# A change to a kernel

A Trainium2 kernel in raw Bass. Each change is traced through the code before it is run; then its result is given, and at the end why.

## The inputs

From the reference program:

~~~python
kernel_name = 'mk_decoder_postln_d1_seqx_r8_2ddfc9'
~~~

The reference program's inputs, by name, type and shape:

~~~text
x: float32 [16, 128, 256]
ctx_2048: float32 [16, 128, 256]
mask_Bx1xSxS_fk0: float32 [16, 1, 128, 128]
L0_attn_Wqkv: float32 [768, 256]
L0_attn_bqkv: float32 [768]
L0_attn_Wo: float32 [256, 256]
L0_attn_bo: float32 [256]
L0_xattn_Wq: float32 [256, 256]
L0_xattn_Wk: float32 [256, 256]
L0_xattn_Wv: float32 [256, 256]
L0_xattn_Wo: float32 [256, 256]
L0_xattn_gate: float32 [1, 32, 1, 1]
L0_ffn_wq: float32 [256, 2048]
L0_ffn_bq: float32 [2048]
L0_ffn_wk: float32 [256, 2048]
L0_ffn_bk: float32 [2048]
L0_ffn_wv: float32 [256, 2048]
L0_ffn_bv: float32 [2048]
L0_ffn_wo: float32 [2048, 256]
L0_ffn_bo: float32 [256]
L0_ffn_ln1_w: float32 [256]
L0_ffn_ln1_b: float32 [256]
L0_ffn_ln2_w: float32 [256]
L0_ffn_ln2_b: float32 [256]
L0_ffn_w_gate: float32 [256, 4]
L0_ffn_we1: float32 [4, 256, 256]
L0_ffn_be1: float32 [4, 256]
L0_ffn_we2: float32 [4, 256, 256]
L0_ffn_be2: float32 [4, 256]
~~~

## The kernel

This version passes the check below. Parts that the changes do not touch are left out, as marked.

~~~python
from contextlib import ExitStack
import numpy as np
import concourse.bass as bass
from concourse import mybir
F32 = mybir.dt.float32
F32R = mybir.dt.float32r
BF16 = mybir.dt.bfloat16
ALU = mybir.AluOpType
ACT = mybir.ActivationFunctionType
AX = mybir.AxisListType
EPS = 1e-5
VIA = {False: lambda t, i: False, True: lambda t, i: False}
FMAX = 3.4028234663852886e38
NB, S, D = 16, 128, 256
PAIRS_Q = [0, 0, 0, 1, 1, 2]
PAIRS_K = [0, 1, 2, 0, 1, 0]
class Lane:
    def __init__(self):
        self.todo, self.cur, self.rest = [], None, 0
    def busy(self):
        return self.cur is not None or len(self.todo) > 0
    def tick(self, force=False):
        self.rest -= 1
        if self.rest > 0 and not force:
            return
        while self.cur is not None or self.todo:
            if self.cur is None:
                self.cur = self.todo.pop(0)()
            r = next(self.cur, 0)
            if r:
                self.rest = r
                return
            self.cur = None
class Prog:
    def __init__(self, nc, ctx):
        self.nc, self.ctx = nc, ctx
        self.q = {e: [] for e in ("pe", "dve", "act", "pool", "sp")}
        self.sems, self.count, self.seen = {}, {}, {}
    def sem(self, name):
        if name not in self.sems:
            self.sems[name] = self.ctx.enter_context(self.nc.semaphore(name))
            self.count[name] = 0
        return self.sems[name]
    def wait(self, eng, toks):
        for t in toks:
            if t is None:
                continue
            name, v = t
            if self.seen.get((eng, name), 0) < v:
                self.seen[(eng, name)] = v
                s = self.sem(name)
                self.q[eng].append(lambda e, s=s, v=v: e.wait_ge(s, v))
    def op(self, eng, fn, waits=(), inc=None, by=1):
        self.wait(eng, waits)
        if inc is None:
            self.q[eng].append(fn)
            return None
        s = self.sem(inc)
        self.count[inc] += by
        self.q[eng].append(lambda e: fn(e).then_inc(s, by))
        return (inc, self.count[inc])
    def dma(self, out, in_, waits, inc, eng="sp"):
        return self.op(eng, lambda e: e.dma_start(out, in_), waits, inc, 16)
    def emit(self):
        with self.nc.Block() as block:
            def run(name):
                def body(e):
                    for f in self.q[name]:
                        f(e)
                return body
            block.sync(run("sp"))
            block.gpsimd(run("pool"))
            block.scalar(run("act"))
            block.vector(run("dve"))
            block.tensor(run("pe"))
def mm3(P, out, lh, ll, rh, rl, waits, start, stop, inc=None, skip=False):
    tok = None
    for n, (a, b) in enumerate(((lh, rh), (lh, rl), (ll, rh))):
        tok = P.op("pe", lambda e, a=a, b=b, n=n: e.matmul(
            out, a, b, start=start and n == 0, stop=stop and n == 2, skip_group_check=skip),
            waits if n == 0 else (), inc if n == 2 else None)
    return tok
def program(nc, I, out, phases=4, nchunks=8):
    ctx = ExitStack()
    P = Prog(nc, ctx)
    def sb(name, shape, dt=F32, st=ctx):
        return st.enter_context(nc.sbuf_tensor(name, shape, dt))
    bank = [ctx.enter_context(nc.psum_tensor(f"bank{k}", [128, 512], F32)) for k in range(8)]
    free = [() for _ in range(8)]
    X = sb("X", [128, NB, D])
# ... lines 91 to 97 left out
    ve = sb("ve", [128, 8])
    rstd = sb("rstd", [128, 8])
    loads = [P.dma(ident[:, :], I["c_ident"], (), "ld_c"),
             P.dma(causal[:, :], I["c_causal"], (), "ld_c"),
             P.dma(causalT[:, :], I["c_causalT"], (), "ld_c")]
    t_c = loads[-1]
    xv = I["x"].rearrange("b p d -> p b d")
    t_x = [P.dma(X[:, 2 * c:2 * c + 2, :], xv[:, 2 * c:2 * c + 2, :], (), f"ld_x{c}") for c in range(8)]
    t_idb = P.op("dve", lambda e: e.tensor_copy(identb[:, :], ident[:, :]), [t_c], "k_dve")
    t_half = P.op("dve", lambda e: e.memset(mhalf[:, :], -0.5), (), "k_dve")
    xdone = {b: (t_x[b // 2],) for b in range(NB)}
    ln_n = [0]
    ln_free = [() for _ in range(8)]
    z_free = [()]
    def layernorm(src, srcw, dst, dstw, name):
        k = ln_n[0] % 8
        ln_n[0] += 1
        t = P.op("dve", lambda e: e.bn_stats(stat[:, k, :], src), [*srcw, *ln_free[k]], "ln_dve")
        t = P.op("dve", lambda e: e.bn_aggr(mv[:, k, :], stat[:, k, :]), [t], "ln_dve")
        t = P.op("dve", lambda e: e.tensor_scalar(ve[:, k:k + 1], mv[:, k, 1:2], EPS, None, ALU.add), [t], "ln_dve")
        t = P.op("pool", lambda e: e.tensor_tensor(rstd[:, k:k + 1], ve[:, k:k + 1], mhalf[:, 0:1], ALU.pow),
                 [t, t_half], "ln_pool")
        def last():
            t2 = P.op("dve", lambda e: e.tensor_scalar(dst, src, mv[:, k, 0:1], rstd[:, k:k + 1],
                                                       ALU.subtract, ALU.mult), [t, *dstw], name)
            ln_free[k] = (t2,)
            return t2
        return last
    st_ab = ExitStack()
    STK = sb("stk", [128, 320, 128], BF16, st_ab)
    VPOOL = sb("vpool", [128, 256, 32], F32, st_ab)
    XTh_ = [sb(f"XTh{i}", [128, 2, 256], F32R, st_ab) for i in range(2)]
    XTl_ = [sb(f"XTl{i}", [128, 2, 256], F32R, st_ab) for i in range(2)]
    ab = sb("ab", [128, 2, 256], F32, st_ab)
    tt = sb("tt", [128, 4, 256], F32, st_ab)
    y = sb("y", [128, 2, 256], F32, st_ab)
    z = sb("z", [128, D], F32, st_ab)
    PB = [sb(f"PB{i}", [128, 3, 2, 256], BF16, st_ab) for i in range(2)]
    PT = [sb(f"PT{i}", [128, 512], F32, st_ab) for i in range(3)]
    R = sb("R", [128, 256], F32, st_ab)
    ON = sb("ON", [128, 256], F32, st_ab)
    OS = sb("OS", [128, 256], F32, st_ab)
    OTh = sb("OTh", [128, 256], F32R, st_ab)
    OTl = sb("OTl", [128, 256], F32R, st_ab)
    sc = {"ab": (), "pb": [(), ()], "npb": 0, "y": (), "tt": (), "bank7": False, "ab_held": False}
    xt_free = [(), ()]
    pt_free = [() for _ in range(3)]
    smallf = {"R": (), "ON": (), "OT": (), "XB": ()}
    ahead_lane, split_lane, end_lane, shift_lane, init_lane = Lane(), Lane(), Lane(), Lane(), Lane()
    lanes = (ahead_lane, split_lane, end_lane, shift_lane, init_lane)
    xnext = {}
    pv_done = {}
    B_STACK = [(i + 3) % 5 for i in range(5)]
    B_VP = [("s", 0, 160), ("a", 0, 192), ("s", 1, 224), ("a", 1, 128), ("s", 2, 96), ("a", 2, 0), ("s", 3, 32), ("a", 3, 64)]
    def drain(which):
        while any(l.busy() for l in which):
            for l in which:
                l.tick(True)
    def small_layer(L, nd, nh, adapter, st):
        nI = nh // 8
        w = 32 // nI
        half = nd // 2
        NQ = 32 if adapter else 16
        KR = 128 if adapter else 99
        KS_ = 128 if adapter else 96
        kinds = ("s", "a") if adapter else ("s",)
        U = (2 if adapter else 1) * 2 * nI
        UU = 2 * nI
        NBUF = 5 if adapter else 10
        NVP = 4 if adapter else 10
        CH = 2
        NCH = nchunks
        nkt = 3 if adapter else 2
        tens = ("q", "k", "a")[:nkt]
        def s_(n, shape, dt=F32):
            return sb(L + "_" + n, shape, dt, st)
        Wh = s_("Wh", [128, 2, 1024], F32R)
        Wl = s_("Wl", [128, 2, 1024], F32R)
        if adapter:
            tabs = s_("tabs", [128, 3, 128])
        else:
            tabs = VPOOL[:, 224:248, :].rearrange("p (t a) b -> p t (a b)", t=6)
        if adapter:
            QS = [STK[:, 64 * j:64 * j + 32, :] for j in B_STACK]
            KS = [STK[:, 64 * j + 32:64 * j + 48, :] for j in B_STACK]
            AS = [STK[:, 64 * j + 48:64 * j + 64, :] for j in B_STACK]
            VP = {k: [None] * NVP for k in kinds}
            for k, i, o in B_VP:
                VP[k][i] = VPOOL[:, o:o + 32, :]
            Wst = [VPOOL[:, 160 + 32 * n:192 + 32 * n, :].rearrange("p a b -> p (a b)") for n in range(2)]
        else:
            QS = [STK[:, 32 * i:32 * i + 16, :] for i in range(NBUF)]
            KS = [STK[:, 32 * i + 16:32 * i + 32, :] for i in range(NBUF)]
            VP = {"s": [VPOOL[:, 16 * i:16 * i + 16, :] for i in range(NVP)]}
            AS = None
# ... lines 193 to 200 left out
        if adapter:
            CX = s_("CX", [128, 2, 256])
            MK = [s_(f"MK{i}", [128, 2, 128]) for i in range(2)]
            MT = [s_(f"MT{i}", [128, 2, 128]) for i in range(2)]
# ... lines 205 to 209 left out
        RW = {k: 3 * nd + (6 if adapter and k == "q" else 0) for k in tens}
        DR = {k: [nc.dram_tensor(f"{L}dr{k}{i}", [2, RW[k] * nh * 128], BF16, kind="Internal").ap()
                  for i in range(2)] for k in tens}
        DS = [nc.dram_tensor(f"{L}ds{i}", [len(kinds), 3 * nh, 128], BF16, kind="Internal").ap() for i in range(2)]
# ... lines 214 to 223 left out
        def split_weights():
            for n in range(2):
                ns = slice(n * 1024, n * 1024 + 1024)
                twh = P.op("act", lambda e, n=n, ns=ns: e.activation(Whf[:, ns], Wst[n], ACT.Copy), [tw], "w_act")
                twl = P.op("dve", lambda e, n=n, ns=ns: e.tensor_tensor(Wlf[:, ns], Wst[n], Whf[:, ns].bitcast(F32), ALU.subtract),
                           [twh], "w_dve")
            wtok[:] = [twh, twl]
            if adapter:
                wtok.append(P.op("act", lambda e: e.activation(tg[:, :], gt[:, :], ACT.Tanh), [tw_g], "w_act"))
# ... lines 233 to 252 left out
        def from_a(bufs):
            out_ = []
            for p in bufs:
                last = [b for b in range(2 * nchunks) if b % 10 == p]
                if last:
                    if ("A", "s", last[-1]) not in pv_done:
                        return None
                    out_.append(pv_done[("A", "s", last[-1])])
            return out_ + [wtok_a[1]]
        def init_stack(i):
            p = 2 * B_STACK[i]
            while from_a((p, p + 1)) is None:
                yield 1
            fr = from_a((p, p + 1))
            ts = [P.op("pool", lambda e, T=T: e.memset(T, 0.0), fr, "z_pool") for T in (QS[i], KS[i], AS[i])]
            yield 1
            for T, r in ((KS, 48), (AS, 51)):
                for g in (0, 64):
                    t_ones[i] = P.dma(T[i][g + r:g + r + 3, :, :], ot[0:3, :], [ts[-1]], f"ld_o{i}")
            for k in tens:
                stack_free[(k, i)] = (ts[-1],)
        def init_vp(k, i, o):
            bufs = (o // 16, o // 16 + 1) if o < 160 else ()
            while from_a(bufs) is None or (o == 224 and ("A", 2 * nchunks - 1) not in xnext):
                yield 1
            more = (*a_last["bo"], *a_last["tabs"]) if o == 224 else ()
            vp_free[(k, i)] = (P.op("pool", lambda e: e.memset(VP[k][i], 0.0), [wtok[1], *more, *from_a(bufs)], "z_pool"),)
            yield 1
# ... lines 281 to 284 left out
        def dr_sem(k, i):
            if not adapter:
                return f"dr_{k}{i}"
            p = 2 * B_STACK[i]
            return {"q": f"dr_q{p}", "k": f"dr_k{p}", "a": f"dr_q{p + 1}"}[k]
        st_ready = {}
        cx_free = [()]
        mk_free = [() for _ in range(2)]
        mask_used = {}
        v_ready, m_ready, mt_ready, c_ready = {}, {}, {}, {}
        def load_small(c):
            i = c % 2
            c_ready[c] = P.dma(CX[:, :, :], I["ctx"].rearrange("b p d -> p b d")[:, 2 * c:2 * c + 2, :],
                               cx_free[0], "ld_cx")
        def load_mask(c):
            i = c % 2
            m_ready[c] = P.dma(MK[i][:, :, :], I["mask"].rearrange("b o p k -> p (b o) k")[:, 2 * c:2 * c + 2, :],
                               mk_free[i], f"ld_mk{i}")
        def pieces(c):
            out_ = []
            i2 = c % 2
            g = 6
            xt, xt_last, t_mk = {}, {}, {}
            def transpose_in(n):
                for b in range(2):
                    src = CX[:, b, :] if n else X[:, 2 * c + b, :]
                    sw = (c_ready[c],) if n else xdone[2 * c + b]
                    for t in range(2):
                        tk = P.op("pe", lambda e, t=t, src=src, b=b: e.transpose(
                            bank[g][:, t * 256 + b * 128:t * 256 + b * 128 + 128], src[:, t * 128:t * 128 + 128], ident[:, :]),
                            [*sw, *free[g], t_c], "xt_pe" if (b, t) == (1, 1) else None)
                if n:
                    cx_free[0] = (tk,)
                    if c + 1 < NCH:
                        load_small(c + 1)
                gh = XTh[n][:, :, :].rearrange("p a b -> p (a b)")
                gl = XTl[n][:, :, :].rearrange("p a b -> p (a b)")
                yield 1
                t1 = P.op("act", lambda e: e.activation(gh, bank[g][:, :], ACT.Copy), [tk, *xt_free[n]], "xt_act")
                yield 1
                t2 = P.op("dve", lambda e: e.tensor_tensor(gl, bank[g][:, :], gh.bitcast(F32), ALU.subtract),
                          [t1, *xt_free[n]], "xt_dve")
                free[g] = (t2,)
                xt[n] = (t1, t2)
                yield 1
            def masks():
                while c >= 2 and c - 2 not in mask_used:
                    yield 1
                for b in range(2):
                    tk = P.op("pe", lambda e, b=b: e.transpose(bank[g][:, b * 128:b * 128 + 128], MK[i2][:, b, :], ident[:, :]),
                              [t_mk[0], *free[g], t_c], "mt_pe" if b else None)
                yield 1
                t1 = P.op("act", lambda e: e.activation(MT[i2][:, :, :].rearrange("p a b -> p (a b)"), bank[g][:, 0:256], ACT.Copy),
                          [tk, *mask_used.get(c - 2, ())], "mt_act")
                free[g] = (t1,)
                mt_ready[c] = (t1, t_mk[0])
            def clamp():
                mkf = MK[i2][:, :, :].rearrange("p a b -> p (a b)")
                t_mk[0] = P.op("dve", lambda e: e.tensor_scalar(mkf, mkf, -FMAX, None, ALU.max), [m_ready[c]], "mk_dve")
                yield 1
            def project(ti):
                k = tens[ti]
                n = 1 if ti == 2 else 0
                col0 = 0 if ti == 0 else 256
                for hf in range(2):
                    for t in range(2):
                        cs = slice(col0 + hf * 128, col0 + hf * 128 + 128)
                        tk = mm3(P, bank[g][:, hf * 256:hf * 256 + 256], Wh[:, t, cs], Wl[:, t, cs],
                                 XTh[n][:, t, :], XTl[n][:, t, :], [*wtok, *xt[n], *free[g]],
                                 t == 0, t == 1, "pj_pe" if (hf, t) == (1, 1) else None)
                    yield 1
                while sc["ab_held"]:
                    yield 1
                sc["ab_held"] = True
                tev = []
                for hf in range(2):
                    if adapter:
                        f = lambda e, hf=hf: e.activation(ab[:, hf, :], bank[g][:, hf * 256:hf * 256 + 256], ACT.Copy,
                                                          scale=1.0 if ti else float(1.0 / np.sqrt(8.0)))
                    else:
                        f = lambda e, hf=hf: e.activation(ab[:, hf, :], bank[g][:, hf * 256:hf * 256 + 256], ACT.Identity,
                                                          bias=bcol[:, 2 * ti + hf:2 * ti + hf + 1])
                    tev.append(P.op("act", f, [tk, *sc["ab"]] + ([] if adapter else [tw_b]), "ab_act"))
                free[g] = (tev[-1],)
                split_lane.todo.append(lambda: split(ti, k, tev[1]))
                yield 2
            def split(ti, k, te):
                pb = sc["npb"] % 2
                sc["npb"] += 1
                if ti == 2:
                    src, e2 = ab, te
                else:
                    src = y
                    v3 = lambda a: a.rearrange("p (b s) -> p b s", b=2)
                    tc = 0 if ti == 0 or adapter else 3
                    v4 = lambda a: a.rearrange("p f (b s) -> p (f b) s", b=2)
                    cosb = tabs[:, tc, :].unsqueeze(1).to_broadcast([128, 4, 128])
                    for hf in range(2):
                        sinb = tabs[:, tc + 1 + hf, :].unsqueeze(1).to_broadcast([128, 2, 128])
                        p1 = P.op("pool", lambda e, hf=hf, sinb=sinb: e.tensor_tensor(
                            v3(tt[:, hf, :]), v3(ab[:, 1 - hf, :]), sinb, ALU.mult), [te, *sc["tt"], tw_t], "rp_pool")
                    d1 = P.op("dve", lambda e: e.tensor_tensor(v4(tt[:, 2:4, :]), v4(ab[:, :, :]), cosb, ALU.mult),
                              [te, *sc["tt"], tw_t], "rp_dve")
                    sc["ab"] = (p1, d1)
                    if not adapter:
                        a_last["tabs"] = (p1, d1)
                    sc["ab_held"] = False
                    e2 = P.op("pool", lambda e: e.tensor_tensor(y[:, :, :], tt[:, 2:4, :], tt[:, 0:2, :], ALU.add),
                              [d1, p1, *sc["y"]], "rp_pool")
                    sc["tt"] = (e2,)
                    yield 2
                h1 = P.op("act", lambda e: e.activation(PB[pb][:, 0, :, :], src[:, :, :], ACT.Copy),
                          [e2, *sc["pb"][pb]], "sp_act")
                h2 = P.op("pool", lambda e: e.tensor_tensor(y[:, :, :], src[:, :, :], PB[pb][:, 0, :, :], ALU.subtract),
                          [h1, *sc["y"]], "sp_pool")
                if ti == 2:
                    sc["ab"] = (h2,)
                    sc["ab_held"] = False
                yield 2
                h3 = P.op("act", lambda e: e.activation(PB[pb][:, 1, :, :], y[:, :, :], ACT.Copy), [h2], "sp_act")
                h4 = P.op("pool", lambda e: e.tensor_tensor(PB[pb][:, 2, :, :], y[:, :, :], PB[pb][:, 1, :, :], ALU.subtract),
                          [h3], "sp_pool")
                sc["y"] = (h4,)
                yield 1
                dr = DR[k][i2]
                wv = dr[:, 0:3 * nd * nh * 128].rearrange("b (a p t) -> b p a t", a=6, p=128)
                for b in range(2):
                    twr = P.dma(wv[b], PB[pb][:, :, :, b * 128:b * 128 + 128].rearrange("p a f t -> p (a f) t"),
                                [h4], f"dw_{k}{i2}")
                sc["pb"][pb] = (twr,)
                yield 2
                rows = dr.rearrange("b (r c) -> b r c", c=nh * 128)
                for b in range(2):
                    i3 = (2 * c + b) % NBUF
                    while (k, i3) not in stack_free:
                        yield 1
                    fr = stack_free.pop((k, i3))
                    T = {"q": QS, "k": KS, "a": AS}[k][i3]
# ... lines 423 to 436 left out
            def values(n, b):
                k = kinds[n]
                bi = (2 * c + b) % NVP
                while (k, bi) not in vp_free:
                    yield 1
                fr = vp_free.pop((k, bi))
                for t in range(2):
                    xs = slice(b * 128, b * 128 + 128)
                    tk = mm3(P, bank[g][:, 0:256], XTh[n][:, t, xs], XTl[n][:, t, xs], Wh[:, t, 512:768], Wl[:, t, 512:768],
                             [*xt[n], *wtok, *free[g]], t == 0, t == 1, "v_pe" if t else None)
                if b:
                    xt_free[n] = (tk,)
                yield 1
                vv = VP[k][bi][:, :, :].rearrange("p (g i) x -> p g i x", i=nI)
                src = bank[g][:, 0:256].rearrange("p (g i x) -> p g i x", i=nI, x=nd)
                for i in range(nI):
                    t1 = P.op("act", lambda e, i=i: e.activation(vv[:, :, i, w * i:w * i + w], src[:, :, i, :], ACT.Copy),
                              [tk, *fr], "v_act")
                free[g] = (t1,)
                v_ready[(k, 2 * c + b)] = t1
                yield 2
            if adapter:
                out_ += [lambda: transpose_in(1)]
            out_ += [lambda: transpose_in(0), lambda: project(0), lambda: project(1)]
            if adapter:
                out_ += [lambda: project(2), clamp, masks]
            for n in range(nkt - 1):
                for b in range(2):
                    out_.append(lambda n=n, b=b: values(n, b))
            return out_
        s_red, pv_last, shift_ready, o_done = {}, {}, {}, {}
        nmf = [(), ()]
        nmT_free = [(), ()]
        nmb_free = [()]
        def unit_of(u):
            b, r = divmod(u, U)
            kd, r = divmod(r, UU)
            t, i = divmod(r, nI)
            return b, kd, t, i, [(nh // 2) * t + nI * j + i for j in range(4)]
        def kst(kd):
            return (KS, AS)[kd] if adapter else KS
        def max_unit(u):
            b, kd, t, i, hs = unit_of(u)
            c, bb = divmod(b, 2)
            i3 = b % NBUF
            ts = slice(0, 128)
            kb = u % 2
            wt = [st_ready[("q", b)], st_ready[("a" if kd else "k", b)], t_ones[i3], *free[kb]]
            for j, h in enumerate(hs):
                tk = P.op("pe", lambda e, j=j, h=h: e.matmul(
                    bank[kb][:, j * 128:j * 128 + 128], QS[i3][0:KS_, h, ts], kst(kd)[i3][0:KS_, h % 16, ts],
                    start=True, stop=True), wt, "s_pe" if j == 3 else None)
            while nmf[b % 2] is None:
                shift_lane.tick(True)
            m = nm[b % 2]
            dst = m[:, kd, t, i, :]
            if kd == 0:
                mk = MK[c % 2][:, bb, :] if adapter else causal[:, :]
                mw = mt_ready[c] if adapter else (t_c,)
                for j in range(4):
                    sl = bank[kb][:, j * 128:j * 128 + 128]
                    tr = P.op("dve", lambda e, j=j, sl=sl: e.tensor_tensor_reduce(
                        out=sl, in0=sl, in1=mk, scale=-1.0, scalar=FMAX, op0=ALU.add, op1=ALU.min,
                        accum_out=dst[:, j:j + 1]), [tk, *mw, *nmf[b % 2]], "m_dve" if j == 3 else None)
            else:
                tr = P.op("dve", lambda e: e.tensor_reduce(dst, bank[kb][:, :].rearrange("p (a b) -> p a b", a=4),
                                                           AX.X, ALU.max, negate=True), [tk, *nmf[b % 2]], "m_dve")
            free[kb] = (tr,)
            if b % 2 == 1 and u % U == UU - 1:
                mk_free[c % 2] = (tr,)
            if u % U == U - 1:
                nmf[b % 2] = None
                shift_lane.todo.append(lambda: shift(b, tr))
        def shift(b, tr):
            c, bb = divmod(b, 2)
            i3 = b % NBUF
            nk = len(kinds)
            W_ = nk * nh
            src = nm[b % 2][:, :, :, :, :]
            t1 = None
            for kd in range(nk):
                for t in range(2):
                    o = t * (nh // 2)
                    t1 = P.op("dve", lambda e, kd=kd, t=t, o=o: e.tensor_copy(
                        nr[:, kd, o:o + nh // 2].rearrange("p (j i) -> p i j", j=4), src[:, kd, t, :, :]),
                        [tr, *nmb_free[0]], "sh_dve")
            nmf[b % 2] = (t1,)
            t2 = P.op("dve", lambda e: e.tensor_copy(nmb[:, :, 0, :], nr[:, :, :]), [t1, *nmb_free[0]], "sh_dve")
            t3 = P.op("dve", lambda e: e.tensor_tensor(nb[:, :, :], nr[:, :, :], nmb[:, :, 0, :], ALU.subtract), [t2], "sh_dve")
            t4 = P.op("dve", lambda e: e.tensor_copy(nmb[:, :, 1, :], nb[:, :, :]), [t3], "sh_dve")
            t5 = P.op("dve", lambda e: e.tensor_tensor(nmb[:, :, 2, :], nb[:, :, :], nmb[:, :, 1, :], ALU.subtract), [t4], "sh_dve")
            yield 2
            while sc["bank7"]:
                yield 1
            sc["bank7"] = True
            g = 7
            gv = bank[g][:, :].bitcast(BF16)
            for kd in range(nk):
                tk = P.op("pe", lambda e, kd=kd: e.transpose(gv[0:3 * nh, kd * 128:kd * 128 + 128],
                                                             nmb[:, kd, :, :].rearrange("p a b -> p (a b)"), identb[:, :]),
                          [t5, t_idb, *free[g]], "sh_pe" if kd == nk - 1 else None)
            nmb_free[0] = (tk,)
            yield 1
            nT = nmT[b % 2]
            ta = P.op("act", lambda e: e.activation(nT[:, :, :].rearrange("p a b -> p (a b)"), gv[0:3 * nh, 0:nk * 128], ACT.Copy),
                      [tk, *nmT_free[b % 2]], "sh_act")
            free[g] = (ta,)
            sc["bank7"] = False
            ds = DS[b % 2]
            td = P.dma(ds.rearrange("k p t -> p k t"), nT[:, :, :], [ta], f"ds{L}{b % 2}")
            nmT_free[b % 2] = (td,)
            yield 1
            dv = ds.rearrange("k (p h) t -> (k p) h t", p=3)
            for hg in range(2 if adapter else 1):
                row = 64 * hg + 48 if adapter else 96
                td = P.dma(QS[i3][row:row + 3 * nk, 16 * hg:16 * hg + 16, :], dv[:, 16 * hg:16 * hg + 16, :], [td],
                           f"dsh{L}{b % 2}")
            shift_ready[b] = td
        def via_pool(t, i):
            return VIA[adapter](t, i)
        def main_unit(u):
            b, kd, t, i, hs = unit_of(u)
            c, bb = divmod(b, 2)
            i3 = b % NBUF
            ts = slice(0, 128)
            kb = 2 + u % 2
            for j, h in enumerate(hs):
                tk = P.op("pe", lambda e, j=j, h=h: e.matmul(
                    bank[kb][:, j * 128:j * 128 + 128], kst(kd)[i3][0:KR, h % 16, ts], QS[i3][0:KR, h, ts],
                    start=True, stop=True), [shift_ready[b], t_ones[i3], *free[kb]], "t_pe" if j == 3 else None)
            pi = u % 3
            if kd == 0:
                mk = (MT[c % 2][:, bb, :] if adapter else causalT[:, :]).unsqueeze(1).to_broadcast([128, 4, 128])
                v4 = lambda a: a.rearrange("p (a b) -> p a b", a=4)
                mw = mt_ready[c] if adapter else (t_c,)
                if via_pool(t, i):
                    tm = P.op("act", lambda e: e.activation(PT[pi][:, :], bank[kb][:, :], ACT.Copy), [tk, *pt_free[pi]], "mt_act")
                    free[kb] = (tm,)
                    tm = P.op("pool", lambda e: e.tensor_tensor(v4(PT[pi][:, :]), v4(PT[pi][:, :]), mk, ALU.add),
                              [tm, *mw], "mt_pool")
                    return pi, tm
                tm = P.op("dve", lambda e: e.tensor_tensor(v4(PT[pi][:, :]), v4(bank[kb][:, :]), mk, ALU.add),
                          [tk, *pt_free[pi], *mw], "mt_dve")
                free[kb] = (tm,)
                te = P.op("act", lambda e: e.activation(PT[pi][:, :], PT[pi][:, :], ACT.Exp), [tm], "e_act")
            else:
                te = P.op("act", lambda e: e.activation(PT[pi][:, :], bank[kb][:, :], ACT.Exp), [tk, *pt_free[pi]], "e_act")
                free[kb] = (te,)
            return te
        def late_exp(pi, tm):
            return P.op("act", lambda e: e.activation(PT[pi][:, :], PT[pi][:, :], ACT.Exp), [tm], "e_act")
        def pv_unit(u, te):
            b, kd, t, i, hs = unit_of(u)
            ob = 4 + (b * len(kinds) + kd) % 2
            k = kinds[kd]
            bi = b % NVP
            first = (t, i) == (0, 0)
            last = (t, i) == (1, nI - 1)
            wt = [te, v_ready[(k, b)], t_one, *free[ob]]
            pi = u % 3
            for den in range(2):
                for j, h in enumerate(hs):
                    lw = ones[:, i, :] if den else VP[k][bi][:, h, :]
                    cs = den * 256 + t * 128
                    tk = P.op("pe", lambda e, j=j, lw=lw, cs=cs, den=den: e.matmul(
                        bank[ob][32 * j:32 * j + 32, cs:cs + 128], lw, PT[pi][:, j * 128:j * 128 + 128],
                        start=first and den == 0, stop=last and den == 1, skip_group_check=True),
                        wt, "pv_pe" if (den, j) == (1, 3) else None)
            pt_free[pi] = (tk,)
# ... lines 606 to 615 left out
        def normalise(b, kd, ob, tk):
# ... lines 617 to 620 left out
                          [tk, *smallf["R"]], "n_dve")
                yield 1
            if adapter and kd:
                for t in range(2):
                    sl = slice(t * 128, t * 128 + 128)
                    t2 = P.op("dve", lambda e, t=t, sl=sl: e.scalar_tensor_tensor(
                        out=ON[:, sl], in0=bank[ob][:, sl], scalar=tg[:, t:t + 1], in1=R[:, sl],
                        op0=ALU.mult, op1=ALU.mult), [t1, wtok[2], *smallf["ON"]], "n_dve")
            else:
                t2 = P.op("dve", lambda e: e.tensor_tensor(dst[:, :], bank[ob][:, 0:256], R[:, :], ALU.mult),
                          [t1, *smallf["ON"], *smallf["XB"]], "n_dve")
            free[ob] = (t2,)
            smallf["R"] = (t2,)
            if adapter and kd == 0:
                yield 1
                return
            if adapter:
                t2 = P.op("pool", lambda e: e.tensor_tensor(ON[:, :], ON[:, :], OS[:, :], ALU.add), [t2], "n_pool")
                yield 1
                t3 = P.op("act", lambda e: e.activation(OTh[:, :], ON[:, :], ACT.Copy), [t2, *smallf["OT"]], "n_act")
                t4 = P.op("pool", lambda e: e.tensor_tensor(OTl[:, :], ON[:, :], OTh[:, :].bitcast(F32), ALU.subtract),
                          [t3, *smallf["OT"]], "n_pool")
            else:
                for t in range(2):
                    sl = slice(t * 128, t * 128 + 128)
                    t3 = P.op("act", lambda e, t=t, sl=sl: e.activation(OTh[:, sl], ON[:, sl], ACT.Identity,
                                                                        bias=bcol[:, 4 + t:5 + t]),
                              [t2, *smallf["OT"]], "n_act")
                for t in range(2):
                    sl = slice(t * 128, t * 128 + 128)
                    t4 = P.op("dve", lambda e, t=t, sl=sl: e.scalar_tensor_tensor(
                        out=OTl[:, sl], in0=ON[:, sl], scalar=bcol[:, 4 + t:5 + t], in1=OTh[:, sl].bitcast(F32),
                        op0=ALU.add, op1=ALU.subtract), [t3, *smallf["OT"]], "n_dve")
            smallf["ON"] = (t3, t4)
            if adapter:
                resid = X[:, b, :]
                rw = xdone[b]
            else:
                resid = OS[:, :]
                rw = (P.op("pool", lambda e: e.tensor_tensor(OS[:, :], X[:, b, :], bo, ALU.add),
                           [*xdone[b], tw_bo, *smallf["XB"]], "xb_pool"),)
                a_last["bo"] = rw
            yield 3 if adapter else 5
            toks = (t3, t4)
            while sc["bank7"]:
                yield 1
            sc["bank7"] = True
            g = 7
            for t in range(2):
                sl = slice(t * 128, t * 128 + 128)
                tk = mm3(P, bank[g][:, 0:256], OTh[:, sl], OTl[:, sl], Wh[:, t, 768:1024], Wl[:, t, 768:1024],
                         [*toks, *free[g]], t == 0, t == 1, "wo_pe" if t else None)
            smallf["OT"] = (tk,)
            yield 1
            tz_ = P.op("dve", lambda e: e.tensor_tensor(z[:, :], bank[g][:, 0:256], resid, ALU.add),
                       [tk, *rw, *z_free[0]], "z_dve")
            free[g] = (tz_,)
            sc["bank7"] = False
            smallf["XB"] = (tz_,)
            fin = layernorm(z[:, :], (tz_,), X[:, b, :], (), "ln_dve")
            yield 1
            tx = fin()
            z_free[0] = (tx,)
            xdone[b] = (tx,)
            xnext[(L, b)] = True
            if adapter:
                saved[b] = P.dma(x2d[b], X[:, b, :], [tx], f"sv{b // 4}")
        NU = NCH * 2 * U
        LAG = U + (6 if adapter else 8)
        ahead = 1 if adapter else 2
        if adapter:
            load_small(0)
            for c in range(min(2, NCH)):
                load_mask(c)
        else:
            for c in range(min(ahead, NCH)):
                ahead_lane.todo += pieces(c)
            drain(lanes)
        delay = 6 if adapter else 0
        pend = {}
        def force():
            for l in lanes:
                l.tick(True)
        def step(s):
            r = s % (2 * U)
            if s < NU and r == delay and s // (2 * U) + ahead < NCH:
                ahead_lane.todo += pieces(s // (2 * U) + ahead)
            if s < NU:
                b, kd = s // U, s % U // UU
                while ("q", b) not in st_ready or ("ak"[kd == 0], b) not in st_ready or (adapter and b // 2 not in mt_ready):
                    force()
                max_unit(s)
            shift_lane.tick()
            end_lane.tick()
            ahead_lane.tick()
            split_lane.tick()
            v = s - LAG
            if 0 <= v < NU:
                while v // U not in shift_ready:
                    shift_lane.tick(True)
                    end_lane.tick(True)
                pend[v] = main_unit(v)
            if isinstance(pend.get(v - 1, ("",))[0], int):
                pend[v - 1] = late_exp(*pend[v - 1])
            end_lane.tick()
            ahead_lane.tick()
            split_lane.tick()
            if 0 <= v - 2 < NU:
                b, kd = (v - 2) // U, (v - 2) % U // UU
                while (kinds[kd], b) not in v_ready or free[4 + (b * len(kinds) + kd) % 2] is None:
                    force()
                pv_unit(v - 2, pend.pop(v - 2))
            shift_lane.tick()
# ... lines 734 to 739 left out
            if adapter and s < NU:
                if r == 0 and 2 <= c < NCH:
                    load_mask(c)
        return dict(step=step, n=NU, steps=NU + LAG + 3, pieces=pieces, split_weights=split_weights, wtok=wtok,
                    init=init_q if adapter else None)
    x2d = nc.dram_tensor("x2", [NB, 128, 256], F32, kind="Internal").ap()
    saved = {}
    layer_free, wtok_a, a_last = [], [], {}
    LA = small_layer("A", 16, 16, False, st_ab)
    wtok_a.extend(LA["wtok"])
    LB = small_layer("B", 8, 32, True, st_ab) if phases >= 2 else None
# ... lines 751 to 792 left out
    def norm(b):
        fins[b] = layernorm(src[:, c * n + b, :], xdone[c * n + b], XN[:, b, :], xn_free[b], "xn_dve")
    def norm2(b):
        tn[b] = fins[b]()
# ... lines 797 to 820 left out
def big_attention(P, nc, I, st, st2, sb, bank, free, X, xdone, ident, causal, t_c, layernorm, layer_free, x2d, saved, nb):
    L = "C"
    enter = tuple(layer_free)
    def s_(n, shape, dt=F32):
        return sb(L + "_" + n, shape, dt, st)
    def k_(n, shape, dt=F32):
        return sb(L + "_" + n, shape, dt, st2)
    W = 2048
    Wh = [k_(f"Wh{i}", [128, W], F32R) for i in range(2)]
    Wl = [k_(f"Wl{i}", [128, W], F32R) for i in range(2)]
    XN = k_("XN", [128, 4, 256])
    XF = k_("XF", [128, 2, 512])
# ... lines 833 to 843 left out
    QK = [s_(f"QK{i}", [128, 2, 512]) for i in range(3)]
    V = [s_(f"V{i}", [128, 4, 256]) for i in range(2)]
    Pt = [s_(f"P{i}", [128, 512]) for i in range(2)]
    PT = s_("PT", [128, 512])
# ... lines 848 to 861 left out
    def load_half(src, n, dst, sem, waits):
        return P.dma(dst, src[:, n * 1024:n * 1024 + 1024], waits, sem)
    def split_half(i, n, src, waits):
        ns = slice(n * 1024, n * 1024 + 1024)
        a = P.op("act", lambda e: e.activation(Wh[i][:, ns], src, ACT.Copy), waits, "w_act")
        b = P.op("dve", lambda e: e.tensor_tensor(Wl[i][:, ns], src, Wh[i][:, ns].bitcast(F32), ALU.subtract), [a], "w_dve")
        wt.setdefault(i, ())
        wt[i] += (a, b)
        return b
    gs = [0]
    def gb():
        gs[0] ^= 1
        g = 6 + gs[0]
        def fr(t=None):
            if t is None:
                return free[g]
            free[g] = (t,)
        return g, fr
# ... lines 880 to 892 left out
    def prepare(c):
        return normed_transposed(P, L, c, 4, X, xdone, wcol, t_w, XN, xn_free, XF, XTh[0], XTl[0],
                                 lambda: (*xt_free[0], *xf_free[0]), bank, gb, ident, t_c, layernorm)
# ... lines 896 to 937 left out
    def scores(u):
        qi, kb, qk = u % 2, u % 2, u % 3
        for b in range(4):
            bs = slice(b * 128, b * 128 + 128)
            tk = P.op("pe", lambda e, bs=bs: e.matmul(bank[kb][:, bs], QK[qk][:, 0, bs], QK[qk][:, 1, bs],
                                                      start=True, stop=True),
                      [ready[(u, 0)], ready[(u, 1)], *free[kb]], "s_pe" if b == 3 else None)
        qk_free[qk] = (tk,)
        for b in range(4):
            sl = bank[kb][:, b * 128:b * 128 + 128]
            tr = P.op("dve", lambda e, b=b, sl=sl: e.tensor_tensor_reduce(
                out=sl, in0=sl, in1=causal[:, :], scale=-1.0, scalar=FMAX, op0=ALU.add, op1=ALU.min,
                accum_out=nm[qi][:, b:b + 1]), [tk, *nmf[qi]], "m_dve" if b == 3 else None)
        return tr
    def exps(u, tr):
        qi = kb = u % 2
        for b in range(4):
            bs = slice(b * 128, b * 128 + 128)
            te = P.op("act", lambda e, b=b, bs=bs: e.activation(Pt[qi][:, bs], bank[kb][:, bs], ACT.Exp, scale=-1.0,
                                                                bias=nm[qi][:, b:b + 1], accum_out=sm[qi][:, b:b + 1]),
                      [tr, *p_free[qi], *smf[qi]], "e_act" if b == 3 else None)
        free[kb] = (te,)
        nmf[qi] = (te,)
        return te
    def soft(u, te):
        qi = u % 2
        td = P.op("dve", lambda e: e.reciprocal(rc[qi][:, :], sm[qi][:, :]), [te, *smf[qi]], "r_dve")
        tp = P.op("pool", lambda e: e.tensor_tensor(
            Pt[qi][:, :].rearrange("p (a b) -> p a b", a=4), Pt[qi][:, :].rearrange("p (a b) -> p a b", a=4),
            rc[qi][:, :].unsqueeze(2).to_broadcast([128, 4, 128]), ALU.mult), [td], "r_pool")
        smf[qi] = (tp,)
        return tp
    def turn(u, tp):
        qi = u % 2
        for b in range(4):
            bs = slice(b * 128, b * 128 + 128)
            tk = P.op("pe", lambda e, bs=bs: e.transpose(bank[2][:, bs], Pt[qi][:, bs], ident[:, :]),
                      [tp, t_c, *free[2]], "t_pe" if b == 3 else None)
        p_free[qi] = (tk,)
        ta = P.op("act", lambda e: e.activation(PT[:, :], bank[2][:, :], ACT.Copy), [tk, *pt_free[0]], "pt_act")
        free[2] = (ta,)
        return ta
    def pv(u, c, ta):
        hp, hh = divmod(u % 16, 2)
        h = 2 * hp + hh
        for b in range(4):
            bs = slice(b * 128, b * 128 + 128)
            tk = P.op("pe", lambda e, b=b, bs=bs: e.matmul(bank[3][:, bs], V[hp % 2][:, b, hh * 128:hh * 128 + 128],
                                                           PT[:, bs], start=True, stop=True),
                      [ta, ready[("v", c, hp, 0)], ready[("v", c, hp, 1)], *free[3]], "pv_pe" if b == 3 else None)
        pt_free[0] = (tk,)
# ... lines 989 to 997 left out
    def outp(u, toks):
        hp, hh = divmod(u % 16, 2)
        cs = slice(1536 + hh * 256, 1536 + hh * 256 + 256)
        for b in range(4):
            yb = 4 + b // 2
            bs = slice(b * 128, b * 128 + 128)
            for n, (x_, w_) in enumerate(((OTh, Wh), (OTh, Wl), (OTl, Wh))):
                tk = P.op("pe", lambda e, b=b, n=n, x_=x_, w_=w_, yb=yb, bs=bs: e.matmul(
                    bank[yb][:, (b % 2) * 256:(b % 2) * 256 + 256], x_[:, bs], w_[hp][:, cs],
                    start=(u % 16 == 0 and b % 2 == 0 and n == 0), stop=(u % 16 == 15 and b % 2 == 1 and n == 2),
                    skip_group_check=True), [*toks, *wt[hp], *free[yb]], "y_pe" if (b, n) == (3, 2) else None)
        ot_free[0] = (tk,)
        return tk
    def residual(c, tk):
        for b in range(4):
            yb = 4 + b // 2
            bi = 4 * c + b
            t1 = P.op("dve", lambda e, b=b, yb=yb, bi=bi: e.tensor_tensor(
                X[:, bi, :], bank[yb][:, (b % 2) * 256:(b % 2) * 256 + 256], X[:, bi, :], ALU.add),
                [tk, *xdone[bi], saved[bi]], "x_dve")
            free[yb] = (t1,)
            t2 = P.op("pool", lambda e, bi=bi: e.tensor_tensor(X[:, bi, :], X[:, bi, :], bo[:, :], ALU.add),
                      [t1, t_bo], "x_pool")
            xdone[bi] = (t2,)
# ... lines 1022 to 1031 left out
    NU = 16 * nch
    te, tp, ta, to, w_last = {}, {}, {}, {}, {}
# ... lines 1034 to 1042 left out
    for u in range(NU + 3):
# ... lines 1044 to 1074 left out
        if c + 1 < nch:
# ... lines 1076 to 1079 left out
            if r == 13:
                xt_free[0] = (tlast,)
                while steps:
                    steps.pop(0)()
        elif c + 1 == nch:
# ... lines 1085 to 1102 left out
            if r == 13:
                xt_free[0] = (tlast,)
                while dsteps:
                    dsteps.pop(0)()
    layer_free.clear()
    layer_free.extend([tk, *xdone[nb - 1], *[t for k in range(8) for t in free[k]]])
    return dict(Wh=Wh[:2], Wl=Wl[:2], XN=XN, XF=XF, XTh=XTh[0], XTl=XTl[0], wcol=wcol2, t_w=t_w2, xt=dxt, wt=(*wt[0], *wt[1]))
def experts(P, nc, I, st, sb, bank, free, X, xdone, ident, causal, t_c, layernorm, layer_free, x2d, saved, nb, ov, kept):
    L = "D"
    enter = tuple(layer_free)
    def s_(n, shape, dt=F32):
        return sb(L + "_" + n, shape, dt, st)
# ... lines 1115 to 1119 left out
    XN = kept["XN"]
    XF = [kept["XF"], s_("XF1", [128, 2, 512])]
    XTh = [kept["XTh"], s_("XTh1", [128, 2, 512], F32R)]
    XTl = [kept["XTl"], s_("XTl1", [128, 2, 512], F32R)]
    G = [s_(f"G{i}", [128, 512]) for i in range(2)]
    HH = [s_(f"HH{i}", [128, 8, 512], F32R) for i in range(2)]
    HL = [s_(f"HL{i}", [128, 8, 512], F32R) for i in range(2)]
# ... lines 1127 to 1147 left out
    def gb():
        gs[0] = (gs[0] + 1) % 4
        g = 4 + gs[0]
        def fr(t=None):
            if t is None:
                return free[g]
            free[g] = (t,)
        return g, fr
# ... lines 1156 to 1164 left out
    def load_x2(c):
        x2t[c] = P.dma(X2[c % 2][:, :, :], x2d[4 * c:4 * c + 4].rearrange("b p d -> p b d"),
                       [*[saved[4 * c + b] for b in range(4)], *x2_free[c % 2]], f"ld_x2{c % 2}")
    def prepare(c):
        return normed_transposed(P, L, c, 4, X, xdone, wcol, t_w, XN, xn_free, XF[c % 2], XTh[c % 2], XTl[c % 2],
                                 lambda: xt_free[c % 2], bank, gb, ident, t_c, layernorm)
    def gate(c, xt):
# ... lines 1172 to 1178 left out
        D_ = lambda fn, w: P.op("dve", fn, w, "g_dve")
# ... lines 1180 to 1210 left out
        e_, it = divmod(m, 2)
# ... lines 1212 to 1224 left out
    def combine(c, b, hd, tcomb):
# ... lines 1226 to 1229 left out
        for e_ in range(4):
            kb = e_
            for it in range(2):
                m = e_ * 2 + it
                cs = slice(m * 256, m * 256 + 256)
                tk = mm3(P, bank[kb][:, 0:256], HH[i][:, m, bs], HL[i][:, m, bs], W2h[:, cs], W2l[:, cs],
                         [*hd[m], *wt, *free[kb]], it == 0, it == 1, "o_pe" if it else None)
            t1 = P.op("dve", lambda e, e_=e_, kb=kb: e.tensor_tensor(tb[e_ % 2][:, :], bank[kb][:, 0:256], b2[:, e_, :], ALU.add),
                      [tk, t_b2, *yf[yi]] + ([] if e_ < 2 else [tprev[e_ % 2]]), "o_dve")
            free[kb] = (t1,)
            in1 = X2[i][:, b, :] if e_ == 0 else y[yi][:, :]
            t2 = P.op("dve", lambda e, e_=e_, in1=in1: e.scalar_tensor_tensor(
# ... lines 1242 to 1247 left out
        def last():
            t = fin()
            yf[yi] = (t,)
            P.dma(ov[:, bi, :], X[:, bi, :], [t], "st_o")
# ... lines 1252 to 1288 left out
def tables():
# ... lines 1290 to 1295 left out
    def tab(theta, pos, nh, scale):
        ang = (pos[None, :] * theta[:, None]).astype(f)
        ang = np.repeat(ang, nh, axis=0)
        co, si = np.cos(ang), np.sin(ang)
        sc = f(scale)
        return np.stack([co * sc, -si * sc, si * sc, co, -si, si], axis=1).astype(f)
    bf = mybir.dt.np(BF16)
    c["c_zero"] = np.zeros((6, 4096), bf)
# ... lines 1304 to 1311 left out
    si[64:] *= -1
    sc = f(1.0 / np.sqrt(128.0))
    c["Ctabs"] = np.stack([co * sc, si * sc, co, si], axis=1).astype(f)
    return c
def rows_ktile(w):
    return np.ascontiguousarray(w.reshape(2, 128, -1).transpose(1, 0, 2).reshape(128, -1))
def halves(nd, nh):
    return np.array([h * nd + f * (nd // 2) + d for f in range(2) for d in range(nd // 2) for h in range(nh)])
def layouts(a):
    f = {}
    pA, pB = halves(16, 16), halves(8, 32)
    W = np.asarray(a["L0_attn_Wqkv"]).T
# ... lines 1324 to 1354 left out
def kernel(**inputs):
    import concourse.bacc as bacc
    from concourse.bass_utils import run_bass_kernel_spmd as run
    nc = bacc.Bacc("TRN2", target_bir_lowering=False, num_devices=1)
    arrays = {**tables(), **layouts(inputs)}
    I = {k: nc.dram_tensor("in_" + k, v.shape, mybir.dt.from_np(v.dtype), kind="ExternalInput").ap()
         for k, v in arrays.items()}
    out = nc.dram_tensor("out_0", (NB, S, D), F32, kind="ExternalOutput").ap()
    program(nc, I, out)
    r = run(nc, [{"in_" + k: v for k, v in arrays.items()}], core_ids=[0])
    return r.results[0]["out_0"]
~~~

## The check

Each version is built for the chip and then run in the instruction-level simulator with its race detector on. The run must end, and the outputs must be finite and agree with the reference within bounds. A version can fail by a data race, a semaphore race, a deadlock, NaN or inf, wrong values, a read of memory that it has not written, or a refusal by the build. The simulator fills memory that was never written with NaN and refuses most reads of bytes that still belong to an earlier tile.

## Change 1, to the kernel above

~~~diff
--- before.py
+++ after.py
@@ -9,6 +9,7 @@
 ACT = mybir.ActivationFunctionType
 AX = mybir.AxisListType
 EPS = 1e-5
+M1, M2 = 2, 2
 VIA = {False: lambda t, i: False, True: lambda t, i: False}
 FMAX = 3.4028234663852886e38
 NB, S, D = 16, 128, 256
@@ -139,7 +140,7 @@
     OS = sb("OS", [128, 256], F32, st_ab)
     OTh = sb("OTh", [128, 256], F32R, st_ab)
     OTl = sb("OTl", [128, 256], F32R, st_ab)
-    sc = {"ab": (), "pb": [(), ()], "npb": 0, "y": (), "tt": (), "bank7": False, "ab_held": False}
+    sc = {"ab": (), "pb": [(), ()], "npb": 0, "y": (), "tt": (), "max_bank": 1, "ab_held": False}
     xt_free = [(), ()]
     pt_free = [() for _ in range(3)]
     smallf = {"R": (), "ON": (), "OT": (), "XB": ()}
@@ -326,7 +327,7 @@
                           [t1, *xt_free[n]], "xt_dve")
                 free[g] = (t2,)
                 xt[n] = (t1, t2)
-                yield 1
+                yield M2
             def masks():
                 while c >= 2 and c - 2 not in mask_used:
                     yield 1
@@ -338,6 +339,7 @@
                           [tk, *mask_used.get(c - 2, ())], "mt_act")
                 free[g] = (t1,)
                 mt_ready[c] = (t1, t_mk[0])
+                yield M1
             def clamp():
                 mkf = MK[i2][:, :, :].rearrange("p a b -> p (a b)")
                 t_mk[0] = P.op("dve", lambda e: e.tensor_scalar(mkf, mkf, -FMAX, None, ALU.max), [m_ready[c]], "mk_dve")
@@ -481,6 +483,7 @@
             i3 = b % NBUF
             ts = slice(0, 128)
             kb = u % 2
+            sc["max_bank"] = kb
             wt = [st_ready[("q", b)], st_ready[("a" if kd else "k", b)], t_ones[i3], *free[kb]]
             for j, h in enumerate(hs):
                 tk = P.op("pe", lambda e, j=j, h=h: e.matmul(
@@ -526,22 +529,17 @@
             t4 = P.op("dve", lambda e: e.tensor_copy(nmb[:, :, 1, :], nb[:, :, :]), [t3], "sh_dve")
             t5 = P.op("dve", lambda e: e.tensor_tensor(nmb[:, :, 2, :], nb[:, :, :], nmb[:, :, 1, :], ALU.subtract), [t4], "sh_dve")
             yield 2
-            while sc["bank7"]:
-                yield 1
-            sc["bank7"] = True
-            g = 7
+            g = sc["max_bank"] ^ 1
             gv = bank[g][:, :].bitcast(BF16)
             for kd in range(nk):
                 tk = P.op("pe", lambda e, kd=kd: e.transpose(gv[0:3 * nh, kd * 128:kd * 128 + 128],
                                                              nmb[:, kd, :, :].rearrange("p a b -> p (a b)"), identb[:, :]),
                           [t5, t_idb, *free[g]], "sh_pe" if kd == nk - 1 else None)
             nmb_free[0] = (tk,)
-            yield 1
             nT = nmT[b % 2]
             ta = P.op("act", lambda e: e.activation(nT[:, :, :].rearrange("p a b -> p (a b)"), gv[0:3 * nh, 0:nk * 128], ACT.Copy),
                       [tk, *nmT_free[b % 2]], "sh_act")
             free[g] = (ta,)
-            sc["bank7"] = False
             ds = DS[b % 2]
             td = P.dma(ds.rearrange("k p t -> p k t"), nT[:, :, :], [ta], f"ds{L}{b % 2}")
             nmT_free[b % 2] = (td,)
@@ -550,7 +548,7 @@
             for hg in range(2 if adapter else 1):
                 row = 64 * hg + 48 if adapter else 96
                 td = P.dma(QS[i3][row:row + 3 * nk, 16 * hg:16 * hg + 16, :], dv[:, 16 * hg:16 * hg + 16, :], [td],
-                           f"dsh{L}{b % 2}")
+                           f"dsh{L}{b % (2 if adapter else 4)}")
             shift_ready[b] = td
         def via_pool(t, i):
             return VIA[adapter](t, i)
@@ -662,9 +660,6 @@
                 a_last["bo"] = rw
             yield 3 if adapter else 5
             toks = (t3, t4)
-            while sc["bank7"]:
-                yield 1
-            sc["bank7"] = True
             g = 7
             for t in range(2):
                 sl = slice(t * 128, t * 128 + 128)
@@ -675,7 +670,6 @@
             tz_ = P.op("dve", lambda e: e.tensor_tensor(z[:, :], bank[g][:, 0:256], resid, ALU.add),
                        [tk, *rw, *z_free[0]], "z_dve")
             free[g] = (tz_,)
-            sc["bank7"] = False
             smallf["XB"] = (tz_,)
             fin = layernorm(z[:, :], (tz_,), X[:, b, :], (), "ln_dve")
             yield 1
@@ -686,7 +680,7 @@
             if adapter:
                 saved[b] = P.dma(x2d[b], X[:, b, :], [tx], f"sv{b // 4}")
         NU = NCH * 2 * U
-        LAG = U + (6 if adapter else 8)
+        LAG = U + (11 if adapter else 8)
         ahead = 1 if adapter else 2
         if adapter:
             load_small(0)
~~~

### Trace

1. Hunks in order.
 - `M1, M2 = 2, 2` is added.
 - `sc` loses `bank7` and gains `max_bank`, starting at 1.
 - `transpose_in` ends with `yield M2`, and `masks` gains a final `yield M1`.
 - `max_unit` records `sc["max_bank"] = kb`.
 - `shift` uses bank `max_bank ^ 1` instead of 7. It loses the bank7 gate and the `yield 1` between the transposes and `ta`.
 - The last semaphore of `shift` becomes `dsh{L}{b % 4}` for layer A and stays at 2 for B.
 - `normalise` keeps bank 7 and drops the gate.
 - The LAG of layer B grows from U+6 to U+11.

2. Constants. Layer A: nh 16, nI 2, UU 4, U = 1·2·2 = 4, LAG 12, NBUF 10. Layer B: nh 32, nI 4, UU 8, U 16, LAG 27 (was 22), NBUF 5, NVP 4.

3. Can bank `max_bank ^ 1` collide with a score bank? For a normal tick in A at step 12, `max_unit(12)` sets kb 0, so g = 1. `free[1]` holds the `m_dve` token of unit 11, and the transposes wait `*free[g]`. Unit 13 waits `free[1] = (ta,)`, so DVE, PE and ACT take turns. If the tick is forced inside `max_unit` by `while nmf[b % 2] is None`, kb is already recorded, so g is the other bank and the later `free[kb] = (tr,)` does not overwrite g's token. A forced tick before `max_unit` picks the next bank, whose `wt` is built afterwards from the new `free`. The bank choice is closed by `*free[g]` and `*free[kb]`.

4. Operands in the new bank. The bf16 view takes 3·nh = 48 or 96 partitions and up to 256 columns, and the copy reads exactly that. The scores that follow use `start=True`, so the clearing of bits by a transpose (the Trainium skill, PSUM page) harms no open group.

5. Bank 7 without the gate. Only `normalise` uses it now among the printed small-layer code. The lane runs one generator at a time, and `free[7] = (tz_,)` guards the next `mm3`. For another layer's use, the `free` list is shared. Closed.

6. Layer B LAG 27: can a `while` in the builder spin for ever? `masks` of chunk c needs `mask_used[c-2]`. The last kd=0 unit of that chunk is u = (2c-3)·16+7 = 32c-41. Its main unit runs at step 32c-14 and its pv unit at 32c-12. `max_unit(32c)` demands `mt_ready[c]` at 32c, so either place for the unprinted setting is in time. Pieces are queued at 32c-26, so the lane merely idles.

7. Stack slots in B: b = 2c+1 reuses the slot of 2c-4, whose last main unit is at 16(2c-3)-1+27 = 32c-22, before 32c. VP slots: b = 2c+1 reuses 2c-3, whose last pv is at 16(2c-2)-1+29 = 32c-4, while the new values are wanted no earlier than 32c+45. The two added yields only delay a lane that `force()` can advance. No spin is found.

8. Shift timing in A by hand. `shift(b+2)` is appended in `max_unit` at step 4(b+3)-1. For b = 0 that is step 11. The first tick of step 11 issues the DVE part and sets rest = 2. The end tick makes rest 1. The first `shift_lane.tick()` of step 12 makes rest 0 and issues the transposes. Only after this does step 12 reach `main_unit(v)` with v = 12-12 = 0, the first unit of batch 0.

9. What did the removed `yield 1` hold? Before, `ta` and the DMA into `DS[b % 2]` came at the end tick of step 12, after `main_unit(0)`. That unit puts a PE wait on `shift_ready[0]`, a DVE add on `t_pe`, and an ACT Exp waiting on `tm`. ACT is strict FIFO by the Trainium skill's TensorE page, and its queued wait on `tm` precedes `ta`. So `ta(2)`, and the DMA that waits `[ta]`, followed completion of the `dshA0` read of `DS[0]`.

10. Now `ta(2)` and `P.dma(ds..., [ta], ...)` are issued in the first tick of step 12, before `main_unit(0)`. Which wait orders the batch-0 read `dv` of `DS[0]` before the batch-2 write of `DS[0]`? The write waits `ta(2)`. `ta(2)` waits `sh_pe(2)` and `nmT_free[0]`, which is the batch-0 write of DS, not its read. `sh_pe(2)` waits `t5`, `t_idb` and `free[1]` (max units). The only printed consumer of the read's token is `main_unit`, through `shift_ready[b]`, and no unit of batch 0 is in the PE queue yet.

11. Could the SP queue itself order them? Both DMAs are issued from SP. The Trainium skill's DMA page orders earlier reads only within one queue of one SDMA engine, and says nothing orders DMAs across the 16. The write has an outer dimension of 48 rows and the read one of 3, so they spread over different engines. Issue order does not close it. The same two DMAs recur for b = 1 at step 16 and every later pair in A.

12. The semaphore. With parity 2, the increments of `dsh(2)` would have raced the unexecuted PE wait for `dsh(0)`. `b % 4` removes that: `dsh(4)` comes in step 20, after `main_unit(0)` is waited for on PE and before later transposes. The new name separates the counters, while `DS` still has two buffers, `for i in range(2)`.

13. Layer B for the same gap: `shift(b+2)` transposes at step 16b+48, and `main_unit` of b begins at 16b+27. PE has passed the wait for `dsh(b)` before `sh_pe(b+2)`, so both DS and parity 2 stay ordered there.

14. Partly omitted `split`, `step` and `normalise` lines could add a tick. An extra tick makes the shift earlier, and no printed line waits on `dsh(b)` elsewhere.

15. Forecast: the bank move, the lag and the semaphore close. The leading fault is the unordered read and rewrite of the DRAM buffer `DS[b % 2]` in layer A, first at batches 0 and 2. It is a structural race, though distance in time would usually keep the values right. The remaining doubt is whether the detector credits DMAs of one issuing queue with order.

Verdict before the run: it fails with a data race (chance of passing: 33 in 100).

### Result

The version passed the check.

## Why change 1 passed

A near version failed with a semaphore race:

~~~text
SemaphoreRace: SP (I-171) increments semaphore 156:dshA0 from 16 to 32 and is not ordered after PE (I-10972)'s wait for it >= 16, which can be met by SP (I-143) (incremented it to 16) and also by this update: on hardware the wait may pass after either.
~~~

From that version to this one:

~~~diff
--- before.py
+++ after.py
@@ -549,5 +549,5 @@
                 row = 64 * hg + 48 if adapter else 96
                 td = P.dma(QS[i3][row:row + 3 * nk, 16 * hg:16 * hg + 16, :], dv[:, 16 * hg:16 * hg + 16, :], [td],
-                           f"dsh{L}{b % 2}")
+                           f"dsh{L}{b % (2 if adapter else 4)}")
             shift_ready[b] = td
         def via_pool(t, i):
~~~

The easiest break is the counter `dshA0`. Removing the `yield 1` in `shift` puts `ta` and the `DS` write of batch 2 on their queues in the first shift tick of step 12, before `main_unit(0)` puts the PE wait on `shift_ready[0]`. That tick's `ta` therefore no longer follows PE's wait. With `b % 2`, batches 0 and 2 share `dshA0`. The message shows this: SP (I-171) takes it from 16 to 32 with PE (I-10972) still free to wait for 16. I-143 is likely batch 0's load, I-171 batch 2's.

With `b % (2 if adapter else 4)`, the next user of `dshA0` is batch 4. Its load follows `ta(4)`, which waits for transposes queued on PE in step 20, behind `main_unit(0)` from step 12. PE has then passed the wait. Layer B starts `main_unit` of b at 16b+27 and transposes b+2 at 16b+48, so two counters suffice.

The rule comes from the message: an increment that a wait does not count, but that could also satisfy it, must be ordered after that wait or after the increments that the wait counts.

The borrowed bank holds because transposes, `ta` and `free[g] = (ta,)` are issued in one tick, so no `max_unit` can be issued between them with a stale `free[g]`.

The trace in hindsight. Step 12 found the deciding line. Step 15 nevertheless ranked first the pair on `DS[b % 2]` from steps 10 and 11: batch 0's load through `dv` and batch 2's `P.dma(ds.rearrange("k p t -> p k t"), ...)`. What was also assumed without checking is that the checker reports such a pair when both DMAs are issued from SP. Step 15 named that doubt and still made the pair the forecast.

The near message reports only the semaphore, and the version with the same two `DS` buffers passed. Within one ring, a later packet's write comes after an earlier packet's read, which would order the pair where both use that ring; no run isolates whether this is why the checker reported nothing. Issue order alone orders nothing across engines, over which a DMA's packets may be spread, and the pass by itself does not show that a chip orders the pair. The passing version has this pair; its effect on a chip is not run. The earlier kernel had `ta` queued behind an Exp that followed PE's wait, which ordered it.

Step 3 closed the bank choice on the waits alone and missed that removing the yield keeps `free[g]` current. The recounted step numbers in 6, 7, 8 and 13 hold.

To carry over. When a producer is moved ahead of its old consumer's wait on another queue, check whether a counter shared in rotation is incremented again by an update that is ordered neither after that wait nor after the increments that it counts, and count how many names the new distance needs. Track the data buffer's reuse separately from the counter's, since the two can differ in depth.
